# A change to a kernel

A Trainium2 kernel in raw Bass. Each change is traced through the code before it is run; then its result is given, and at the end why.

## The inputs

From the reference program:

~~~python
kernel_name = 'mk_prb_d2_jaxref_r8_49e8df'
~~~

The reference program's inputs, by name, type and shape:

~~~text
L0_attn_x: float32 [16, 256, 128]
L0_attn_Wqkv: float32 [384, 128]
L0_attn_Wout: float32 [128, 128]
L0_ffn_wg: float32 [128, 8]
L0_ffn_W: float32 [8, 128, 128]
L0_ffn_b: float32 [8, 128]
L1_attn_Wqkv: float32 [384, 128]
L1_attn_bqkv: float32 [384]
L1_attn_Wout: float32 [128, 128]
L1_attn_bout: float32 [128]
L1_attn_Wgate: float32 [128, 128]
L1_attn_bgate: float32 [128]
L1_attn_pos_bias: float32 [38, 16]
L1_ffn_gate_w: float32 [128, 8]
L1_ffn_gate_b: float32 [8]
L1_ffn_w1: float32 [8, 128, 512]
L1_ffn_b1: float32 [8, 512]
L1_ffn_w2: float32 [8, 512, 128]
L1_ffn_b2: float32 [8, 128]
L1_ffn_ws1: float32 [128, 512]
L1_ffn_bs1: float32 [512]
L1_ffn_ws2: float32 [512, 128]
L1_ffn_bs2: float32 [128]
~~~

## The kernel

This version passes the check below. Parts that the changes do not touch are left out, as marked.

~~~python
from contextlib import ExitStack
import concourse.bass as bass
from concourse import mybir
F32 = mybir.dt.float32
BF16 = mybir.dt.bfloat16
I32 = mybir.dt.int32
ALU = mybir.AluOpType
ACT = mybir.ActivationFunctionType
AX = mybir.AxisListType
P = 128
B, T, D = 16, 256, 128
H, DK = 16, 8
NT = B * T // P
ST = 4
NS = NT // ST
SC = ST * P
E = 8
# ... lines 18 to 22 left out
SCALE = DK ** -0.5
CLIP_HI = 22026.465794806718
CLIP_LO = 4.5399929762484854e-05
BLK = 64
NB = T // BLK
PAIRS = H // 2
VW = 32
UNITS = 5
VB = 4
TWO_ONES = 1.0019378662109375
# ... lines 33 to 38 left out
HID = 512
HC = HID // P
SLOTS = 2 * P
BLOCKS = 2 * B * T // SLOTS + E
# ... lines 43 to 46 left out
def build(nc, x, wqkv0, wout0, wg0, w_exp0, b_exp0, wqkv1, bqkv1, wout1, bout1, wgate1, bgate1, pos_bias,
# ... lines 48 to 55 left out
    with ctx:
        def sb(name, shape, dt=F32):
            return ctx.enter_context(nc.sbuf_tensor(name, shape, dt))
        def sem(name):
            return ctx.enter_context(nc.semaphore(name))
        X = sb("X", [P, NT, D])
        XN = sb("XN", [P, NT, D])
        logit0 = sb("logit0", [P, NT, E])
        ident = sb("ident", [P, P])
        ident16 = sb("ident16", [P, P], BF16)
        two_ident = sb("two_ident", [P, BLK], BF16)
        cap = sb("cap", [P, 2 * T])
# ... lines 68 to 79 stand in the diff
        ones_sq = sb("ones_sq", [P, P])
        rank8 = sb("rank8", [P, E])
        TW = PAIRS * T
# ... lines 83 to 89 left out
        at, block_bufs = 2 * TW, {}
# ... lines 91 to 120 left out
        acc = [sb(f"acc{i}", [P, ST, D]) for i in range(2)]
# ... lines 122 to 125 left out
        rt = [routes[:, i * NT * E:(i + 1) * NT * E].rearrange("p (t e) -> p t e", e=E) for i in range(3)]
        rt += [xstat[:, i * NT * E:(i + 1) * NT * E].rearrange("p (t e) -> p t e", e=E) for i in range(2)]
# ... lines 128 to 134 stand in the diff
        mrest = sb("mrest", [P, NB, PAIRS])
        mparts = sb("mparts", [P, NB, 3, PAIRS], BF16)
        mT = sb("mT", [3 * PAIRS, 2, T], BF16)
        wT0 = sb("wT0", [P, 4, P])
        wv0 = sb("wv0", [P, P + E])
# ... lines 140 to 147 left out
        XNT = sb("XNT", [P, NS * SC])
# ... lines 149 to 153 left out
        ks = [sb(f"ks{u}", [P, PAIRS, SC], BF16) for u in range(2)]
        vals = [sb(f"vals{u}", [P, NB, PAIRS, VW]) for u in range(VB)]
# ... lines 156 to 161 left out
        ungated = heads_T[:, 0].rearrange("p q r -> p (q r)")
        heads = sb("heads", [P, T])
        psS = [ctx.enter_context(nc.psum_tensor(f"psS{i}", [P, 2, 512], F32)) for i in range(2)]
        psN = [ctx.enter_context(nc.psum_tensor(f"psN{i}", [P, 512], F32)) for i in range(2)]
        psA = ctx.enter_context(nc.psum_tensor("psA", [P, 512], F32))
        psB = ctx.enter_context(nc.psum_tensor("psB", [P, 512], F32))
        x_first, x_rest, x_last = sem("x_first"), sem("x_rest"), sem("x_last")
        w_in, wt_ps, wt_done, consts = sem("w_in"), sem("wt_ps"), sem("wt_done"), sem("consts")
        stat_done, mom_done, var_done, pow_done = sem("stat_done"), sem("mom_done"), sem("var_done"), sem("pow_done")
        newt, xn_done, xn_turned, xnT_done = sem("newt"), sem("xn_done"), sem("xn_turned"), sem("xnT_done")
        q_ps, k_ps, v_ps = sem("q_ps"), sem("k_ps"), sem("v_ps")
        hi_done, rest_done, mid_done, lo_done = sem("hi_done"), sem("rest_done"), sem("mid_done"), sem("lo_done")
        v_out, logits_out = sem("v_out"), sem("logits_out")
# ... lines 175 to 178 left out
        rden_done, heads_done, out_ps, x_done = sem("rden_done"), sem("heads_done"), sem("out_ps"), sem("x_done")
        stored = [sem("stored0"), sem("stored1")]
        masks_done, ones_done = sem("masks_done"), sem("ones_done")
        late_in, later_in, wt1_ps, wt1_done = sem("late_in"), sem("later_in"), sem("wt1_ps"), sem("wt1_done")
        lines_done, lines_in = sem("lines_done"), sem("lines_in")
        key_table_in, query_table_in, pos_in = sem("key_table_in"), sem("query_table_in"), sem("pos_in")
        table_step, cap_done, m_in = sem("table_step"), sem("cap_done"), sem("m_in")
# ... lines 186 to 198 stand in the diff
        x_in, w2_in, y_stored, picked_in = ([sem(f"{n}{u}") for u in range(2)] for n in ("x_in", "w2_in", "y_stored", "picked_in"))
# ... lines 200 to 206 left out
        logits_ps, normal_at = sem("logits_ps"), sem("normal_at")
# ... lines 208 to 218 left out
        def normal_T(step, start=0, width=SC):
# ... lines 220 to 222 left out
        def spread_over(t, pattern):
            return bass.AP(tensor=t[:].tensor, offset=t[:].offset, ap=pattern)
# ... lines 225 to 227 left out
        def _(sp):
# ... lines 229 to 236 left out
            def late(dst, src):
                sp.dma_start(dst, src).then_inc(late_in, 16)
            def later(dst, src):
                sp.dma_start(dst, src).then_inc(later_in, 16)
# ... lines 241 to 247 left out
            for c in range(2):
                sp.dma_start(brow[E * HC + HC + c:E * HC + HC + c + 1, :].rearrange("c (a d n) -> c a d n", a=2, d=DK),
# ... lines 250 to 255 stand in the diff
                        sp.wait_ge(done, count)
                        first, copies, stride = PLACES[w][i]
                        for h2 in range(2):
                            sp.dma_start(bass.AP(tensor=scr.tensor,
                                                 offset=scr.offset + (P * (step % 2) + BLK * h2 + DK * first) * PAIRS * SC,
                                                 ap=[[SC, BLK], [DK * stride * PAIRS * SC, copies], [1, SC]]),
                                         bass.AP(tensor=parts[w][:].tensor,
                                                 offset=parts[w][BLK * h2:BLK * (h2 + 1), i, :].offset,
                                                 ap=[[3 * SC, BLK], [0, copies], [1, SC]])).then_inc(scratch_in, 16)
                sp.wait_ge(scratch_in, 192 * (step + 1))
# ... lines 266 to 271 stand in the diff
                        sp.dma_start(to[step % 2][rows].rearrange("r a t -> r (a t)"), scr[step % 2, rows, :]).then_inc(qk_in[step % 2], 16)
            def load_maxima(m):
                sp.wait_ge(negT_done, m + 1)
# ... lines 275 to 288 left out
            def fill_slots(first, rows):
                sp.dma_start(x_slots[first:first + rows, :].rearrange("(p a) d -> p (a d)", p=P),
# ... lines 291 to 301 stand in the diff
            later(ws2_sb[:], ws2.rearrange("(c p) n -> p c n", p=P))
# ... lines 303 to 384 left out
        def _(pool):
# ... lines 386 to 403 left out
            pool.memset(bdiag1[:], 0.0)
# ... lines 405 to 430 stand in the diff
                pool.wait_ge(key_table_in, 32)
# ... lines 432 to 460 left out
            def gather0(at):
# ... lines 462 to 466 left out
                for t in range(ST):
                    pool.indirect_dma_start(acc[at % 2][:, t, :], None, y_slots0,
                                            bass.IndirectOffsetOnAxis(ap=slots0_from[:, at * ST + t:at * ST + t + 1], axis=0))\
# ... lines 470 to 476 stand in the diff
                elif s + 2 < NS and s not in (3, 4):
# ... lines 478 to 542 left out
        def _(dve):
# ... lines 544 to 546 left out
            def moments_of(step):
                for t in range(ST):
                    dve.bn_stats(stats[:, t, :], tokens(step, t)).then_inc(stat_done, 1)
                dve.wait_ge(stat_done, (step + 1) * ST)
                dve.memset(unused[:, 8:9], 0.0)
                for t in range(ST):
                    dve.bn_aggr(moments[:, t, :], stats[:, t, :]).then_inc(mom_done, 1)
                dve.wait_ge(mom_done, (step + 1) * ST)
                dve.tensor_scalar(var_eps[:], moments[:, :, 1], EPS, None, ALU.add).then_inc(var_done, 1)
            def normalise(step):
                dve.wait_ge(pow_done, step + 1)
                dve.tensor_tensor(newton[:], rstd0[:], rstd0[:], ALU.mult).then_inc(newt, 1)
                dve.wait_ge(newt, 4 * step + 1)
                dve.tensor_tensor(newton[:], newton[:], var_eps[:], ALU.mult).then_inc(newt, 1)
                dve.wait_ge(newt, 4 * step + 2)
                dve.tensor_scalar(newton[:], newton[:], -0.5, 1.5, ALU.mult, ALU.add).then_inc(newt, 1)
                dve.wait_ge(newt, 4 * step + 3)
                if step >= 2:
                    dve.wait_ge(xn_done, step - 1)
                dve.tensor_tensor(rstd[:, step % 2], rstd0[:], newton[:], ALU.mult).then_inc(newt, 1)
                dve.wait_ge(newt, 4 * step + 4)
                dve.scalar_tensor_tensor(out=shift[:, step % 2], in0=moments[:, :, 0], scalar=-1.0, in1=rstd[:, step % 2],
                                         op0=ALU.mult, op1=ALU.mult).then_inc(normal_at, 1)
# ... lines 570 to 586 left out
            def finish(u, n):
# ... lines 588 to 592 left out
                for a in range(2):
                    dve.tensor_tensor(divided[:, :, a], heads_T[:, a, :, 0:2 * DK].rearrange("p q (h d) -> p q h d", d=DK),
                                      bass.AP(tensor=rden[:].tensor, offset=rden[:, :, a, :].offset,
                                              ap=[[T // 8, P], [4, T // 32], [1, 2], [0, DK]]), ALU.mult).then_inc(divided_done, 1)
                dve.wait_ge(divided_done, 2 * n + 2)
                turned = divided[:].rearrange("p q a h d -> p (q a h d)")
                if layer[0]:
                    dve.transpose(ungated, turned).then_inc(ungated_done, 1)
# ... lines 601 to 608 stand in the diff
                    dve.transpose(heads[:], turned).then_inc(heads_done, 1)
            def add_out(n):
                dve.wait_ge(out_ps, n + 1)
                ps = psB if n % 2 else psA
                dst = X[:, 2 * (n % B):2 * (n % B) + 2, :]
                dve.tensor_tensor(dst, dst, ps[:, 0:2 * D].rearrange("p (t d) -> p t d", t=2), ALU.add).then_inc(x_done, 1)
# ... lines 615 to 620 stand in the diff
                    for h in range(2):
                        dve.memset(vals[u][rows, :, :, 2 * DK + h:2 * DK + h + 1], float(h == h2))
# ... lines 623 to 630 stand in the diff
            dve.memset(comb[:, NT:, :], 0.0)
# ... lines 632 to 639 left out
            for n in range(run, len(OFFSETS)):
                dve.tensor_copy(lines[:, 1, here + OFFSETS[n]:here + OFFSETS[n] + 1], pbT[:, n:n + 1])
# ... lines 642 to 655 stand in the diff
                for _, at in PAIR_BLOCKS:
# ... lines 657 to 663 stand in the diff
                dve.wait_ge(routing, count[0])
# ... lines 665 to 672 left out
            def places(a, b, n_loc):
                dve.wait_ge(loc_ps, n_loc)
                dve.memset(rt[a][:, 0, :], 0.0)
                dve.tensor_copy(totals_last[:], totals[:, NT - 1, :])
                link(dve.tensor_copy(rt[a][:, 1:NT, :], totals[:, 0:NT - 1, :]))
                k = 1
                while k < NT:
                    dve.tensor_copy(rt[b][:, 0:k, :], rt[a][:, 0:k, :])
                    link(dve.tensor_tensor(rt[b][:, k:NT, :], rt[a][:, k:NT, :], rt[a][:, 0:NT - k, :], ALU.add))
                    a, b, k = b, a, 2 * k
# ... lines 683 to 690 stand in the diff
                link(dve.tensor_tensor(rt[1], logit0[:], wide3(rs[0]), ALU.subtract))
                assert count[0] == SHIFTED_AT
            def weights0():
# ... lines 694 to 702 stand in the diff
                link(dve.tensor_tensor(rt[b], rt[b], spread_over(slot0_of, [[E, P], [0, NT], [1, E]]), ALU.add))
                link(dve.tensor_tensor(rt[b], rt[b], rt[0], ALU.mult))
                link(dve.tensor_reduce(out=rs[0][:], in_=rt[b], axis=AX.X, op=ALU.add))
                dve.tensor_copy(slots0_from[:], rs[0][:])
                dve.tensor_tensor(gate0[:], kept[:], rs[2][:], ALU.mult)
                link(dve.tensor_scalar(rs[1][:], kept[:], -1.0, 1.0, ALU.mult, ALU.add))
                link(dve.tensor_tensor(rs[1][:], rs[1][:], token[:], ALU.mult))
                link(dve.tensor_tensor(rs[0][:], rs[0][:], rs[1][:], ALU.add))
                dve.tensor_copy(slots0_at[:], rs[0][:]).then_inc(slots0_done, 1)
# ... lines 712 to 721 left out
            def stream(at):
                dve.wait_ge(yg_in[at % 2], 64 * (at // 2 + 1))
                for t in range(ST):
                    tile = X[:, at * ST + t, :]
                    last = dve.scalar_tensor_tensor(out=tile, in0=acc[at % 2][:, t, :], scalar=gate0[:, at * ST + t:at * ST + t + 1],
# ... lines 727 to 751 stand in the diff
                clip(n, 0)
                if n >= 2:
# ... lines 754 to 764 stand in the diff
# ... lines 765 to 768 left out
# ... lines 769 to 778 stand in the diff
                if 0 <= e < E:
# ... lines 780 to 804 stand in the diff
            layer[0] = 1
# ... lines 806 to 858 left out
            moments_of(NS + 2)
# ... lines 860 to 868 stand in the diff
                link(dve.scalar_tensor_tensor(out=rt[1].rearrange("p t e -> p (t e)"), in0=rt[0].rearrange("p t e -> p (t e)"),
                                              scalar=-1e38, in1=logit0[:].rearrange("p t e -> p (t e)"), op0=ALU.mult, op1=ALU.add))
# ... lines 871 to 916 left out
            def body1(s, first, last):
                n = 2 * s
                at = s - NS
                for u in range(2):
                    ranks = not (last and u)
                    m = n + u + 1 - B
                    ahead = NS + 2 * at + 3 + u
                    if ranks:
                        maxima(m, 0)
                        maxima(m, 1)
                    add_bias(n + u, 0)
                    if u == 0 and at == 4:
# ... lines 929 to 936 left out
# ... lines 937 to 942 stand in the diff
# ... lines 943 to 1041 left out
        def _(act):
# ... lines 1043 to 1051 left out
            def turn(step):
                act.wait_ge(xn_turned, step + 1)
                act.activation(normal_T(step), psA[:], ACT.Copy).then_inc(xnT_done, 1)
            def normalise(step):
                act.wait_ge(normal_at, step + 1)
                for t in range(ST):
                    last = act.activation(normal_tile(step, t), X[:, step % NS * ST + t, :], ACT.Identity,
                                          scale=rstd[:, step % 2, t:t + 1], bias=shift[:, step % 2, t:t + 1])
                last.then_inc(xn_done, 1)
            def project(step, first):
# ... lines 1062 to 1071 left out
                else:
                    act.activation(parts["k"][:, 0, :], psB[:], ACT.Copy).then_inc(hi_done, 1)
            def values_out(step):
                for u, ps in enumerate((psB, psA) if layer[0] else (psA, psB)):
                    n = 2 * step + u
                    act.wait_ge(v_ps, n + 1)
# ... lines 1078 to 1092 stand in the diff
                    act.wait_ge(y0_ps, e - 1)
                act.activation(x0T[e % 2], (psA if e % 4 < 2 else psB)[:], ACT.Copy).then_inc(x0_done, 1)
            def exps(n, i):
# ... lines 1096 to 1098 left out
                act.activation(probs[i].rearrange("p (a c) -> p a c", a=2), psS[(UNITS * n + i) % 2][:], ACT.Exp,
                               scale=SCALE).then_inc(exp_done, 1)
            layer = [0]
# ... lines 1102 to 1104 left out
            normalise(1)
# ... lines 1106 to 1115 stand in the diff
            act.activation(w0T[:, 4:8, :].rearrange("p c d -> p (c d)"), psB[:], ACT.Copy).then_inc(wt1_done, 1)
            act.wait_ge(wt1_ps, 3)
            for c in range(2):
                act.activation(wT1[:, c, :].rearrange("p (a d n) -> p n a d", a=2, d=DK),
                               psA[:, c * P:(c + 1) * P].rearrange("p (n a d) -> p n a d", n=PAIRS, a=2), ACT.Copy,
                               scale=1.0 if c else SCALE)
            act.activation(wT1[:, 2, :], psA[:, 2 * P:3 * P], ACT.Copy)
            act.activation(wT1[:, 3, :], psA[:, 3 * P:4 * P], ACT.Copy, scale=0.5).then_inc(wt1_done, 1)
            act.activation(wv1[:, 0:P].rearrange("p (a n d) -> p a n d", a=2, n=PAIRS),
                           psA[:, 2 * P:3 * P].rearrange("p (n a d) -> p a n d", a=2, n=PAIRS), ACT.Copy).then_inc(wt1_done, 1)
# ... lines 1126 to 1132 stand in the diff
            def body(s, first, last):
# ... lines 1134 to 1161 stand in the diff
                    values_out(s + 1)
# ... lines 1163 to 1170 stand in the diff
                if 0 <= e < E:
# ... lines 1172 to 1174 left out
            def combT_out(n):
# ... lines 1176 to 1178 left out
                act.activation(combT[0:4 * E, :], psA[0:4 * E, 0:P], ACT.Copy).then_inc(combT_done, 1)
            def gate_out(step):
# ... lines 1181 to 1187 stand in the diff
                    act.wait_ge(m_in, 32 * m)
                ps = psB if m % 2 == 0 else psA
                act.activation(mT[:].rearrange("r h (b i) -> r h b i", b=NB),
                               ps[0:3 * PAIRS, :].rearrange("r (b h i) -> r h b i", b=NB, h=2), ACT.Copy).then_inc(negT_done, 1)
# ... lines 1192 to 1204 left out
            def body1(s, first, last):
                n = 2 * s
                at = s - NS
                if at in (1, 2):
# ... lines 1209 to 1216 stand in the diff
                if s + 2 < 2 * NS:
# ... lines 1218 to 1264 left out
        def _(pe):
# ... lines 1266 to 1270 left out
            def turn(step):
                pe.wait_ge(xn_done, step + 1)
                for t in range(ST):
                    last = pe.transpose(psA[:, t * P:(t + 1) * P], normal_tile(step, t), ident[:])
                last.then_inc(xn_turned, 1)
            def project(step):
                pe.wait_ge(xnT_done, step + 1)
# ... lines 1278 to 1307 stand in the diff
                qb, kb, t0 = qs[n // 2 % 2], ks[n // 2 % 2], n % 2 * T
# ... lines 1309 to 1361 left out
            layer = [0]
# ... lines 1363 to 1366 left out
            values_read(1)
# ... lines 1368 to 1379 stand in the diff
            pe.wait_ge(rest_done, 4)
            for e in range(4):
                last = pe.transpose(psB[:, e * P:(e + 1) * P], acc[1][:, e, :], ident[:])
            last.then_inc(wt1_ps, 1)
            pe.wait_ge(wt1_done, 1)
            for c in range(4):
                last = pe.transpose(psA[:, c * P:(c + 1) * P], wraw1[:, c, :], ident[:])
# ... lines 1387 to 1393 stand in the diff
            pe.wait_ge(masks_done, 3)
            def count_tokens(chosen):
                flat = chosen.rearrange("p t e -> p (t e)")
                pe.matmul(psB[:, 0:NT * E], upper[:], flat, start=True, stop=True)
                pe.matmul(psB[:, NT * E:2 * NT * E], ones_sq[:], flat, start=True, stop=True).then_inc(loc_ps, 1)
# ... lines 1399 to 1411 left out
            def body(s, first, last):
                n = 2 * s
# ... lines 1414 to 1422 stand in the diff
                if n:
# ... lines 1424 to 1426 left out
                if n:
                    pe.wait_ge(x_done, n - 1)
# ... lines 1429 to 1450 stand in the diff
                score(n, 4)
                if n:
                    pe.wait_ge(rest_done, 2 * min(s + 2, NS - 1) + 2)
                    out_project(1, n - 1)
                if experts:
                    pe.wait_ge(heads_done, n)
                    expert(e)
                    pe.wait_ge(rest_done, 2 * min(s + 2, NS - 1) + 1)
# ... lines 1459 to 1470 stand in the diff
                    values(s + 1)
                score(n + 1, 3)
                if experts:
                    pe.wait_ge(y0_done, e + 2)
# ... lines 1475 to 1491 stand in the diff
                    expert(e + 2)
# ... lines 1493 to 1557 left out
            def gate(step):
                pe.matmul(psA[:], wT1[:, 4, :], normal_T(step), start=True, stop=True).then_inc(gate_ps, 1)
            def values1(step):
                for u, ps in ((0, psB), (1, psA)):
                    if u == 0:
# ... lines 1563 to 1577 stand in the diff
            out_project(1, B - 1)
            layer[0] = 1
            pe.wait_ge(x_done, B)
# ... lines 1581 to 1588 left out
            def body1(s, first, last):
# ... lines 1590 to 1593 left out
                if not first:
                    weigh(n - 1, 1)
# ... lines 1596 to 1609 stand in the diff
                if not first:
                    weigh(n - 1, 2)
# ... lines 1612 to 1618 stand in the diff
                rank(m + 1, 3)
# ... lines 1620 to 1640 left out
                score1(n + 1, 1)
# ... lines 1642 to 1647 stand in the diff
                    count_tokens(rt[1])
# ... lines 1649 to 1654 left out
# ... lines 1655 to 1660 stand in the diff
                    pe.wait_ge(routing, PLACED1_AT)
# ... lines 1662 to 1747 left out
~~~

## The check

Each version is built for the chip and then run in the instruction-level simulator with its race detector on. The run must end, and the outputs must be finite and agree with the reference within bounds. A version can fail by a data race, a semaphore race, a deadlock, NaN or inf, wrong values, a read of memory that it has not written, or a refusal by the build. The simulator fills memory that was never written with NaN and refuses most reads of bytes that still belong to an earlier tile. The race detector takes semaphore waits and drains, with what follows from them, as order. Queue order serves between TensorE's matmuls and transposes, except in the row-tile case below; on another engine it does not order a compute instruction's write after an earlier compute instruction's read, whatever the distance. It also counts as data races, when nothing orders them, two engines on one PSUM bank and 32-partition quadrant, reads included; two matmuls from different row tiles of one tiling mode into one bank and quadrant; and two Pool instructions in which different Q7 cores both read or both write the same 16 partitions, the cores being counted from each operand's start partition. A wait on an engine's compute instruction covers its earlier compute instructions. Most reads of SBUF or PSUM bytes last written under another tensor's name are refused, padding included.

## Change 1, to the kernel above

~~~diff
--- before.py
+++ after.py
@@ -68,12 +68,8 @@
         wT1 = sb("wT1", [P, 5, P])
         wv1 = sb("wv1", [P, P + E])
         w0T = sb("w0T", [P, E, P])
-        bcol = sb("bcol", [P, E * HC + HC + 3])
+        bcol = sb("bcol", [P, E * HC + HC + 4])
         bqkg = sb("bqkg", [P, 3])
-        bias_f = sb("bias_f", [3, 4, 2, BLK])
-        bias_b = sb("bias_b", [3, 2, 2, BLK], BF16)
-        bias_v = sb("bias_v", [3, 2, NB, BLK], BF16)
-        ones3 = sb("ones3", [3, BLK], BF16)
         bias_g = sb("bias_g", [P, E])
         bdiag1 = sb("bdiag1", [4 * E + 2, ST, D])
         upper = sb("upper", [P, P])
@@ -128,7 +124,7 @@
         wraw1 = routes[:, 0:5 * P].rearrange("p (c n) -> p c n", c=5)
         rs = [sb(f"rs{i}", [P, NT]) for i in range(4)]
         eg = [sb(f"eg{u}", [P, SC]) for u in range(3)]
-        brow = eg[0][0:E * HC + HC + 3, 0:P]
+        brow = eg[0][0:E * HC + HC + 4, 0:P]
         unused = sb("unused", [P, 9])
         granules = sb("granules", [P, UNITS * 16])
         smax = sb("smax", [P, NB, PAIRS])
@@ -186,13 +182,13 @@
         routing, loc_ps, route_exp, comb_done = sem("routing"), sem("loc_ps"), sem("route_exp"), sem("comb_done")
         comb_s_done, combT_ps, combT_done = sem("comb_s_done"), sem("combT_ps"), sem("combT_done")
         bias_ps = sem("bias_ps")
-        gate_ps, eg_out = sem("gate_ps"), sem("eg_out")
+        gate_ps, gate_read, eg_out = sem("gate_ps"), sem("gate_read"), sem("eg_out")
         ranked, maxed, neg_done, negT_ps, negT_done = sem("ranked"), sem("maxed"), sem("neg_done"), sem("negT_ps"), sem("negT_done")
         neg_step, lined, bias_added = sem("neg_step"), sem("lined"), sem("bias_added")
         combined, bias_step = sem("combined"), sem("bias_step")
-        ONEHOT_AT, SHIFTED_AT, PLACED_AT, BOTH_AT, SECOND_AT, PLACED1_AT = 5, 6, 15, 37, 38, 45
+        ONEHOT_AT, SHIFTED_AT, PLACED_AT, BOTH_AT, SECOND_AT, PLACED1_AT = 6, 7, 16, 38, 39, 46
         WT1 = 5
-        LATE, LATER = 10, 18
+        LATE, LATER = 11, 16
         biased = sem("biased")
         slots_done, table_done = sem("slots_done"), sem("table_done")
         spare_in, slots_in = sem("spare_in"), sem("slots_in")
@@ -250,6 +246,7 @@
                              bqkv1[c * P:(c + 1) * P].rearrange("(c n a d) -> c a d n", c=1, n=PAIRS, a=2),
                              allow_slow_non_contiguous=True).then_inc(late_in, 16)
             late(brow[E * HC + HC + 2:E * HC + HC + 3, :], bgate1.rearrange("(c p) -> c p", p=P))
+            late(brow[E * HC + HC + 3:E * HC + HC + 4, :], bqkv1[2 * P:3 * P].rearrange("(c p) -> c p", p=P))
             def spread(step):
                 for w, scr, n in (("q", scr_q, 0), ("k", scr_k, 1)):
                     for i, (done, count) in enumerate(((hi_done, 2 * step + n + 1), (mid_done, 2 * step + n + 1), (lo_done, 2 * step + n + 1))):
@@ -266,6 +263,8 @@
             def load(step):
                 if step >= 2:
                     sp.wait_ge(scored, 2 * UNITS * (step - 1))
+                else:
+                    sp.wait_ge(consts, 5)
                 for scr, to in ((scr_q, qs), (scr_k, ks)):
                     for h2 in range(2):
                         rows = slice(BLK * h2, BLK * h2 + HROWS)
@@ -291,11 +290,7 @@
                              x_rows[0:rows, :].rearrange("(p a) d -> p (a d)", p=P)).then_inc(spare_in, 16)
             sp.wait_ge(lines_done, 1)
             sp.dma_start(scr_line.rearrange("a h c -> h a c"), lines).then_inc(lines_in, 16)
-            sp.wait_ge(consts, 5)
             sp.dma_start(b0_all, b_exp0.rearrange("(a e) d -> a (e d)", a=1).to_broadcast([P, E * D])).then_inc(b0_in, 16)
-            for h2 in range(2):
-                later(bias_f[:, 0, h2, :].rearrange("a (b d) -> a b d", d=DK),
-                      bass.AP(tensor=bqkv1.tensor, offset=bqkv1.offset + 2 * P + DK * h2, ap=[[0, 3], [2 * DK, PAIRS], [1, DK]]))
             later(bias_g[:], gate_b.rearrange("(a n) -> a n", a=1).to_broadcast([P, E]))
             later(wv1[:, P:P + E], gate_w)
             later(ws1_sb[:], ws1)
@@ -405,26 +400,25 @@
             def power(step):
                 pool.wait_ge(var_done, step + 1)
                 pool.tensor_tensor(rstd0[:], var_eps[:], minus_half[:], ALU.pow).then_inc(pow_done, 1)
-            pool.wait_ge(consts, 4)
-            power(0)
-            pool.wait_ge(xn_done, 1)
-            for u in range(VB):
-                pool.memset(vals[u][:, :, :, 0:2 * DK], 0.0)
-                pool.memset(vals[u][:, :, :, 2 * DK + 2:VW], 0.0)
-            for u in range(2):
-                last = pool.memset(ks[u][:].rearrange("p a t -> p (a t)").bitcast(F32), TWO_ONES)
-            last.then_inc(consts, 1)
             def low(step):
                 for n, w in enumerate("qk"):
                     pool.wait_ge(rest_done, 2 * step + n + 1)
                     pool.tensor_copy(parts[w][:, 1, :], rest[w][:]).then_inc(mid_done, 1)
                     pool.wait_ge(mid_done, 2 * step + n + 1)
                     pool.tensor_tensor(parts[w][:, 2, :], rest[w][:], parts[w][:, 1, :], ALU.subtract).then_inc(lo_done, 1)
+            pool.wait_ge(consts, 4)
+            power(0)
+            power(1)
             low(0)
-            power(1)
+            for u in range(2):
+                last = pool.memset(ks[u][:].rearrange("p a t -> p (a t)").bitcast(F32), TWO_ONES)
+            last.then_inc(consts, 1)
+            for u in range(VB):
+                pool.memset(vals[u][:, :, :, 0:2 * DK], 0.0)
+                last = pool.memset(vals[u][:, :, :, 2 * DK + 2:VW], 0.0)
+            last.then_inc(consts, 1)
             low(1)
-            for step in range(2, 5):
-                power(step)
+            power(2)
             def backward(t):
                 return bass.AP(tensor=t.tensor, offset=t.offset + T - 1, ap=[t.ap[0], [T, PAIRS], [-1, T]])
             def split_key_table():
@@ -470,7 +464,8 @@
                         .then_inc(yg_in[at % 2], 16)
             def body(s, first, last):
                 if s == 0:
-                    power(5)
+                    for step in range(3, 6):
+                        power(step)
                     low(2)
                     power(6)
                     power(7)
@@ -601,8 +596,8 @@
                     dve.wait_ge(ungated_done, n + 1 - B)
                     dve.wait_ge(eg_out, n // 2 - NS + 1)
                     dve.wait_ge(out_ps, n)
-                    dve.scalar_tensor_tensor(out=heads[:], in0=eg[n // 2 % 3][:, u * T:(u + 1) * T], scalar=1.0, in1=ungated,
-                                             op0=ALU.add, op1=ALU.mult).then_inc(heads_done, 1)
+                    dve.scalar_tensor_tensor(out=heads[:], in0=ungated, scalar=bcol[:, E * HC + HC + 3:E * HC + HC + 4],
+                                             in1=eg[n // 2 % 3][:, u * T:(u + 1) * T], op0=ALU.add, op1=ALU.mult).then_inc(heads_done, 1)
                 else:
                     if n:
                         dve.wait_ge(out_ps, n)
@@ -615,6 +610,9 @@
             dve.wait_ge(x_first, 16)
             moments_of(0)
             normalise(0)
+            dve.wait_ge(x_rest, 16)
+            moments_of(1)
+            normalise(1)
             for u in range(VB):
                 for h2 in range(2):
                     rows = slice(BLK * h2, BLK * (h2 + 1))
@@ -623,8 +621,8 @@
             dve.wait_ge(masks_done, 1)
             for h2 in range(2):
                 rows = slice(BLK * h2, BLK * (h2 + 1))
-                dve.tensor_copy(two_ident[rows, :], ident[rows, rows])
-            dve.memset(ones3[:], 1.0).then_inc(ones_done, 1)
+                last = dve.tensor_copy(two_ident[rows, :], ident[rows, rows])
+            last.then_inc(ones_done, 1)
             for e in range(E):
                 last = dve.memset(rank8[:, e:e + 1], float(E - e))
             dve.memset(combT[4 * E:4 * E + 2, :], 1.0)
@@ -642,14 +640,10 @@
                 last = dve.tensor_copy(lines[:, 0, back - OFFSETS[n]:back - OFFSETS[n] + 1], pbT[:, n:n + 1])
             last.then_inc(lines_done, 1)
             split(0)
-            dve.wait_ge(x_rest, 16)
-            moments_of(1)
-            normalise(1)
             split(1)
             dve.wait_ge(x_last, 16)
-            for step in range(2, 5):
-                moments_of(step)
-                normalise(step)
+            moments_of(2)
+            normalise(2)
             dve.wait_ge(cap_done, 1)
             for h2 in range(2):
                 rows = slice(BLK * h2, BLK * (h2 + 1))
@@ -657,7 +651,7 @@
                     last = dve.tensor_copy(cap[rows, at:at + BLK], triangle[rows, rows])
             last.then_inc(cap_done, 1)
             dve.wait_ge(cap_done, 2)
-            count = [0]
+            count, where = [0], [0, 0]
             def link(instruction):
                 count[0] += 1
                 instruction.then_inc(routing, 1)
@@ -683,8 +677,19 @@
                 link(dve.tensor_tensor(rt[b], psB[:, 0:NT * E].rearrange("p (t e) -> p t e", e=E), rt[a], ALU.add))
                 return a, b
             totals = psB[:, NT * E:2 * NT * E].rearrange("p (t e) -> p t e", e=E)
+            def turn_logits():
+                dve.wait_ge(logits_ps, layer[0] + 1)
+                for r, ps in enumerate((psA, psB)):
+                    last = dve.transpose(acc[r][:].rearrange("p t d -> p (t d)"), ps[:])
+                last.then_inc(logits_out, 1)
+                dve.wait_ge(logits_out, layer[0] + 1)
+            def half_logits(r):
+                return acc[r][:].rearrange("p t (a e) -> p (t a) e", e=32)[:, :, 0:E]
             def choose0():
-                dve.wait_ge(logits_out, 1)
+                dve.wait_ge(wt1_ps, 4)
+                for r in range(2):
+                    last = dve.tensor_copy(logit0[:, NT // 2 * r:NT // 2 * (r + 1), :], half_logits(r))
+                link(last)
                 link(dve.tensor_reduce(out=rs[0][:], in_=logit0[:], axis=AX.X, op=ALU.max))
                 first_of(rt[0], rs[0], logit0[:])
                 assert count[0] == ONEHOT_AT
@@ -694,9 +699,11 @@
                 dve.wait_ge(route_exp, 1)
                 link(dve.tensor_reduce(out=rs[1][:], in_=rt[1], axis=AX.X, op=ALU.add))
                 link(dve.reciprocal(rs[2][:], rs[1][:]))
+            def places0():
+                where[:] = places(1, 2, 1)
+                assert count[0] == PLACED_AT
             def slots0():
-                a, b = places(1, 2, 1)
-                assert count[0] == PLACED_AT
+                a, b = where
                 link(dve.tensor_scalar(rt[a], rt[b], float(CAP), None, ALU.is_lt))
                 link(dve.tensor_tensor(rt[0], rt[a], rt[0], ALU.mult))
                 link(dve.tensor_reduce(out=kept[:], in_=rt[0], axis=AX.X, op=ALU.add))
@@ -727,25 +734,6 @@
                                                     in1=tile, op0=ALU.mult, op1=ALU.add)
                 last.then_inc(streamed, 1)
                 dve.wait_ge(streamed, at + 1)
-            def split_bias():
-                dve.wait_ge(later_in, 16 * LATER)
-                dve.tensor_copy(bias_b[:, 0], bias_f[:, 0]).then_inc(bias_step, 1)
-                dve.wait_ge(bias_step, 1)
-                dve.tensor_tensor(bias_f[:, 1], bias_f[:, 0], bias_b[:, 0], ALU.subtract).then_inc(bias_step, 1)
-                dve.wait_ge(bias_step, 2)
-                dve.tensor_copy(bias_b[:, 1], bias_f[:, 1]).then_inc(bias_step, 1)
-                dve.wait_ge(bias_step, 3)
-                dve.tensor_tensor(bias_f[:, 2], bias_f[:, 1], bias_b[:, 1], ALU.subtract).then_inc(bias_step, 1)
-                dve.tensor_scalar(bias_f[:, 3], bias_b[:, 0], ident[0:3, 0:1], None, ALU.mult).then_inc(bias_step, 1)
-                dve.wait_ge(bias_step, 5)
-                dve.scalar_tensor_tensor(out=bias_f[:, 0], in0=bias_b[:, 1], scalar=ident[0:3, 1:2], in1=bias_f[:, 3],
-                                         op0=ALU.mult, op1=ALU.add).then_inc(bias_step, 1)
-                dve.wait_ge(bias_step, 6)
-                dve.scalar_tensor_tensor(out=bias_f[:, 3], in0=bias_f[:, 2], scalar=ident[0:3, 2:3], in1=bias_f[:, 0],
-                                         op0=ALU.mult, op1=ALU.add).then_inc(bias_step, 1)
-                dve.wait_ge(bias_step, 7)
-                dve.tensor_copy(bias_v[:], bass.AP(tensor=bias_f[:].tensor, offset=bias_f[:, 3].offset,
-                                                   ap=[[8 * BLK, 3], [BLK, 2], [0, NB], [1, BLK]])).then_inc(ones_done, 1)
             def body(s, first, last):
                 n = 2 * s
                 e = AT_ONCE * (s - FIRST_EXPERTS)
@@ -754,11 +742,17 @@
                     add_out(n - 2)
                 if e > 0:
                     add_bias0(e - 2)
+                if s == 0:
+                    moments_of(3)
+                    normalise(3)
                 clip(n, 1)
                 if n:
                     finish(1, n - 1)
                 if e > 0:
                     add_bias0(e - 1)
+                if s == 0:
+                    moments_of(4)
+                    normalise(4)
                 clip(n, 2)
                 if s == 0:
                     moments_of(5)
@@ -769,10 +763,8 @@
                 if s == 0:
                     normalise(5)
                     moments_of(6)
-                if s == 1:
-                    split_bias()
                 if s == 2:
-                    choose0()
+                    weights0()
                 clip(n + 1, 0)
                 if n:
                     add_out(n - 1)
@@ -780,25 +772,29 @@
                     add_bias0(e)
                 clip(n + 1, 1)
                 finish(0, n)
-                if s == 2:
-                    weights0()
                 if 0 <= e < E:
                     add_bias0(e + 1)
+                if s == 2:
+                    places0()
                 clip(n + 1, 2)
                 if s == 0:
                     normalise(6)
                     moments_of(7)
+                if s == 2:
+                    slots0()
                 clip(n + 1, 3)
                 if s == 0:
                     normalise(7)
+                if s == 1:
+                    turn_logits()
                 if last:
                     stream(0)
                     moments_of(NS)
                 clip(n + 1, 4)
                 if last:
                     normalise(NS)
-                if s == 2:
-                    slots0()
+                if s == 1:
+                    choose0()
             steps(body)
             add_out(B - 2)
             finish(1, B - 1)
@@ -860,9 +856,11 @@
             normalise(NS + 2)
             dve.wait_ge(table_step, 1)
             def choose_first():
-                dve.wait_ge(logits_out, 2)
                 dve.wait_ge(later_in, 16 * LATER)
-                link(dve.tensor_tensor(logit0[:], logit0[:], spread_over(bias_g, [[E, P], [0, NT], [1, E]]), ALU.add))
+                for r in range(2):
+                    last = dve.tensor_tensor(logit0[:, NT // 2 * r:NT // 2 * (r + 1), :], half_logits(r),
+                                             spread_over(bias_g, [[E, P], [0, NT // 2], [1, E]]), ALU.add)
+                link(last)
                 link(dve.tensor_reduce(out=rs[0][:], in_=logit0[:], axis=AX.X, op=ALU.max))
                 first_of(rt[0], rs[0], logit0[:])
             def choose_second():
@@ -937,6 +935,7 @@
                     if ranks:
                         maxima(m, 3)
                     if u and at == 3:
+                        turn_logits()
                         choose_first()
                     if u and at == 4:
                         places1()
@@ -1078,15 +1077,12 @@
                     if n >= VB:
                         act.wait_ge(weighed, 3 * (n - VB) + 3)
                     else:
-                        act.wait_ge(consts, 5)
+                        act.wait_ge(consts, 6)
                     for h2 in range(2):
                         rows = slice(BLK * h2, BLK * (h2 + 1))
                         at = vals[n % VB][rows, :, :, DK * h2:DK * (h2 + 1)]
                         last = act.activation(at, ps[rows, 0:T].rearrange("p (b a d) -> p b a d", b=NB, d=DK), ACT.Copy)
                     last.then_inc(v_out, 1)
-            def logits_read():
-                act.wait_ge(logits_ps, layer[0] + 1)
-                act.activation(logit0[:].rearrange("p t e -> p (t e)"), psA[:, 0:NT * E], ACT.Copy).then_inc(logits_out, 1)
             def take_expert(e):
                 act.wait_ge(x0_turned, e + 1)
                 if e >= 2:
@@ -1106,10 +1102,7 @@
             values_out(0)
             turn(1)
             project(1, False)
-            for step in range(2, 4):
-                normalise(step)
-                turn(step)
-            normalise(4)
+            normalise(2)
             act.wait_ge(wt1_ps, 1)
             act.activation(w0T[:, 0:4, :].rearrange("p c d -> p (c d)"), psA[:], ACT.Copy).then_inc(wt1_done, 1)
             act.wait_ge(wt1_ps, 2)
@@ -1126,7 +1119,7 @@
             act.wait_ge(wt1_ps, 4)
             act.activation(wT1[:, 4, :], psB[:, 0:P], ACT.Copy)
             nb = E * HC + HC
-            act.activation(bcol[:], psB[:, P:P + nb + 3], ACT.Copy)
+            act.activation(bcol[:], psB[:, P:P + nb + 4], ACT.Copy)
             act.activation(bqkg[:, 0:1], psB[:, P + nb:P + nb + 1], ACT.Copy, scale=SCALE)
             act.activation(bqkg[:, 1:2], psB[:, P + nb + 1:P + nb + 2], ACT.Copy)
             act.activation(bqkg[:, 2:3], psB[:, P + nb + 2:P + nb + 3], ACT.Copy, scale=0.5).then_inc(wt1_done, 1)
@@ -1134,28 +1127,34 @@
                 n = 2 * s
                 e = AT_ONCE * (s - FIRST_EXPERTS)
                 exps(n, 0)
+                if s == 0:
+                    turn(2)
+                    normalise(3)
                 if s == 1:
                     normalise(7)
                 exps(n, 1)
+                if s == 0:
+                    turn(3)
+                    normalise(4)
                 exps(n, 2)
                 if s < 2:
                     turn(2 * s + 4)
-                if s == 2:
-                    logits_read()
                 if 0 <= e < E:
                     take_expert(e)
                 exps(n, 3)
+                if s == 1:
+                    turn(7)
                 if s + 2 < NS:
                     project(s + 2, False)
                 exps(n, 4)
+                if s == 2:
+                    act.wait_ge(routing, SHIFTED_AT)
+                    act.activation(rt[1], rt[1], ACT.Exp).then_inc(route_exp, 1)
                 if 0 <= e < E:
                     take_expert(e + 1)
                 exps(n + 1, 0)
                 if s == 0:
                     normalise(5)
-                if s == 2:
-                    act.wait_ge(routing, SHIFTED_AT)
-                    act.activation(rt[1], rt[1], ACT.Exp).then_inc(route_exp, 1)
                 exps(n + 1, 1)
                 exps(n + 1, 2)
                 if not last:
@@ -1163,8 +1162,8 @@
                 exps(n + 1, 3)
                 if s == 0:
                     normalise(6)
-                if s < 2:
-                    turn(2 * s + 5)
+                if s == 0:
+                    turn(5)
                 if 0 <= e < E:
                     take_expert(e + 2)
                 exps(n + 1, 4)
@@ -1181,7 +1180,9 @@
                 act.wait_ge(gate_ps, step - NS + 1)
                 if step >= NS + 3:
                     act.wait_ge(heads_done, 2 * step - 4)
-                act.activation(eg[step % 3][:], psA[:], ACT.Tanh, scale=0.5, bias=bqkg[:, 2:3]).then_inc(eg_out, 1)
+                act.activation(eg[step % 3][:], psA[:], ACT.Tanh, scale=0.5, bias=bqkg[:, 2:3]).then_inc(gate_read, 1)
+                act.wait_ge(gate_read, step - NS + 1)
+                act.activation(eg[step % 3][:], eg[step % 3][:], ACT.Identity, bias=ones_sq[:, 0:1]).then_inc(eg_out, 1)
             def maxima_out(m):
                 act.wait_ge(negT_ps, m + 1)
                 if m:
@@ -1209,8 +1210,6 @@
                     normalise(NS + 2 * at + 2)
                 if at < 3:
                     turn(NS + 2 * at + 2)
-                if at == 3:
-                    logits_read()
                 if not last:
                     gate_out(s + 1)
                 exps1(n, 0)
@@ -1278,30 +1277,27 @@
                 w = wT1 if layer[0] else wT0
                 pe.matmul(psA[:], w[:, 0, :], normal_T(step), start=True, stop=True).then_inc(q_ps, 1)
                 pe.matmul(psB[:], w[:, 1, :], normal_T(step), start=True, stop=True).then_inc(k_ps, 1)
-            def value_product(step, u, ps, wv, biased_too):
-                for h2 in range(2):
-                    rows = slice(BLK * h2, BLK * (h2 + 1))
-                    if biased_too:
-                        pe.matmul(ps[rows, 0:T], ones3[:], bias_v[:, h2].rearrange("a b d -> a (b d)"), start=True, stop=False,
-                                  skip_group_check=True)
+            def value_product(step, u, ps, wv):
                 for b in range(NB):
                     for h2 in range(2):
                         at = u * T + b * BLK
                         last = pe.matmul(ps[BLK * h2:BLK * (h2 + 1), b * BLK:(b + 1) * BLK], normal_T(step, at, BLK),
-                                         wv[:, h2 * BLK:(h2 + 1) * BLK], start=(b == 0 and not biased_too), stop=True,
-                                         skip_group_check=True)
+                                         wv[:, h2 * BLK:(h2 + 1) * BLK], start=(b == 0), stop=True, skip_group_check=True)
                 last.then_inc(v_ps, 1)
             def logits(wv):
-                for t in range(NT):
-                    last = pe.matmul(psA[:, E * t:E * (t + 1)], XNT[:, t * P:(t + 1) * P], wv[:, P:P + E], start=(t == 0), stop=True,
-                                     skip_group_check=True)
+                for r, ps in enumerate((psA, psB)):
+                    for g in range(4):
+                        at = r * NT // 2 * P + 32 * g
+                        last = pe.matmul(ps[32 * g:32 * g + E, :], wv[:, P:P + E],
+                                         bass.AP(tensor=XNT[:].tensor, offset=XNT[:, at:at + 1].offset,
+                                                 ap=[[NS * SC, P], [P, NT // 2], [1, 32]]), start=True, stop=True, skip_group_check=True)
                 last.then_inc(logits_ps, 1)
             def values(step):
                 for u, ps in ((0, psA), (1, psB)):
                     pe.wait_ge(rest_done, 2 * min(step + (step > 0), NS - 1) + u + 1)
                     if u and step > 1:
                         pe.wait_ge(x_done, 2 * step - 2)
-                    value_product(step, u, ps, wv0, False)
+                    value_product(step, u, ps, wv0)
             def values_read(n):
                 pe.wait_ge(v_out, n)
             def score_unit(n, i, ps, rows, done):
@@ -1368,12 +1364,8 @@
             turn(1)
             values_read(2)
             project(1)
+            pe.wait_ge(late_in, 16 * LATE)
             pe.wait_ge(rest_done, 3)
-            turn(2)
-            pe.wait_ge(xnT_done, 3)
-            turn(3)
-            pe.wait_ge(late_in, 16 * LATE)
-            pe.wait_ge(xnT_done, 4)
             for e in range(4):
                 last = pe.transpose(psA[:, e * P:(e + 1) * P], acc[0][:, e, :], ident[:])
             last.then_inc(wt1_ps, 1)
@@ -1387,7 +1379,7 @@
             last.then_inc(wt1_ps, 1)
             pe.wait_ge(wt1_done, 2)
             pe.transpose(psB[:, 0:P], wraw1[:, 4, :], ident[:])
-            nb = E * HC + HC + 3
+            nb = E * HC + HC + 4
             pe.transpose(psB[:, P:P + nb], brow, ident[0:nb, 0:nb]).then_inc(wt1_ps, 1)
             pe.wait_ge(wt1_done, WT1)
             pe.wait_ge(ones_done, 1)
@@ -1414,9 +1406,14 @@
                 e = AT_ONCE * (s - FIRST_EXPERTS)
                 experts = 0 <= e < E
                 score(n, 0)
+                if s == 0:
+                    turn(2)
                 if n:
                     weigh(n - 1, 1)
                 score(n, 1)
+                if s == 0:
+                    pe.wait_ge(xnT_done, 3)
+                    turn(3)
                 if e > 0:
                     pe.wait_ge(y0_done, e - 1)
                     expert(e - 1)
@@ -1429,22 +1426,20 @@
                 if s < 2:
                     pe.wait_ge(xnT_done, 2 * s + 4)
                     turn(2 * s + 4)
-                if s == 2:
-                    pe.wait_ge(xnT_done, NS)
-                    logits(wv0)
                 if experts:
                     turn_expert(e)
                 score(n, 3)
+                if s == 1:
+                    pe.wait_ge(xnT_done, 7)
+                    turn(7)
                 if e > 0:
                     pe.wait_ge(y0_done, e)
                 weigh(n, 0)
                 if s + 2 < NS:
-                    if s < 2:
-                        pe.wait_ge(xnT_done, 2 * s + 5)
-                    if s == 2:
-                        pe.wait_ge(logits_out, 1)
-                    if s == 3:
-                        pe.wait_ge(routing, PLACED_AT)
+                    if s == 0:
+                        pe.wait_ge(xnT_done, 5)
+                    if s == 1:
+                        pe.wait_ge(xnT_done, 8)
                     if experts:
                         pe.wait_ge(x0_done, e + 1)
                     project(s + 2)
@@ -1459,12 +1454,18 @@
                     turn_expert(e + 1)
                 score(n + 1, 0)
                 weigh(n, 1)
+                if s == 2:
+                    pe.wait_ge(x_done, n)
+                    pe.wait_ge(routing, ONEHOT_AT)
+                    count_tokens(rt[0])
                 score(n + 1, 1)
                 if experts:
                     pe.wait_ge(y0_done, e + 1)
                     expert(e + 1)
                 weigh(n, 2)
                 score(n + 1, 2)
+                if s == 2:
+                    pe.wait_ge(routing, PLACED_AT)
                 if not last:
                     if experts:
                         pe.wait_ge(x0_done, e + 2)
@@ -1475,17 +1476,18 @@
                 weigh(n + 1, 0)
                 if not last:
                     values_read(n + 4)
-                if s < 2:
-                    turn(2 * s + 5)
-                if s == 2:
-                    pe.wait_ge(routing, ONEHOT_AT)
-                    count_tokens(rt[0])
+                if s == 0:
+                    turn(5)
+                if s == 1:
+                    logits(wv0)
                 if experts:
                     pe.wait_ge(x_done, n)
                     turn_expert(e + 2)
                 score(n + 1, 4)
-                if s < 2:
-                    pe.wait_ge(xnT_done, 2 * s + 6)
+                if s == 0:
+                    pe.wait_ge(xnT_done, 6)
+                if s == 1:
+                    pe.wait_ge(logits_out, 1)
                 out_project(0, n)
                 if experts:
                     pe.wait_ge(heads_done, n + 1)
@@ -1563,15 +1565,14 @@
                         pe.wait_ge(rest_done, 2 * min(step + (step > NS), 2 * NS - 1) + 2)
                     else:
                         pe.wait_ge(rest_done, 2 * min(step + (step > NS), 2 * NS - 1) + 1)
-                    value_product(step, u, ps, wv1, True)
+                    value_product(step, u, ps, wv1)
             pe.wait_ge(wt1_done, WT1)
             pe.wait_ge(later_in, 16 * LATER)
-            pe.wait_ge(ones_done, 2)
             pe.wait_ge(x_done, B - 1)
             turn(NS)
             pe.wait_ge(xnT_done, NS + 1)
             gate(NS)
-            pe.wait_ge(eg_out, 1)
+            pe.wait_ge(gate_read, 1)
             project(NS)
             layer[0] = 0
             pe.wait_ge(rest_done, 2 * NS + 2)
@@ -1596,14 +1597,11 @@
                     pe.wait_ge(x_done, n - 1)
                 if at < 3:
                     turn(NS + 2 * at + 2)
-                if at == 3:
-                    pe.wait_ge(xnT_done, 2 * NS)
-                    logits(wv1)
                 rank(m + 1, 1)
                 if at < 3:
                     pe.wait_ge(xnT_done, NS + 2 * at + 3)
                 if at == 3:
-                    pe.wait_ge(logits_out, 2)
+                    pe.wait_ge(xnT_done, 2 * NS)
                 if not last:
                     gate(s + 1)
                 score1(n, 0)
@@ -1612,7 +1610,7 @@
                 rank(m + 1, 2)
                 pe.wait_ge(negT_done, m + 1)
                 if not last:
-                    pe.wait_ge(eg_out, s + 2 - NS)
+                    pe.wait_ge(gate_read, s + 2 - NS)
                 if s + 2 < 2 * NS:
                     project(s + 2)
                 score1(n, 1)
@@ -1642,6 +1640,11 @@
                 if at < 3:
                     pe.wait_ge(negT_done, m + 2)
                     turn(NS + 2 * at + 3)
+                if at == 3:
+                    pe.wait_ge(negT_done, m + 2)
+                    pe.wait_ge(x_done, n)
+                    values_read(n + 4)
+                    logits(wv1)
                 if at == 4:
                     pe.wait_ge(x_done, n)
                     pe.wait_ge(routing, BOTH_AT)
@@ -1655,6 +1658,8 @@
                 pe.wait_ge(negT_done, m + 2)
                 if at < 3:
                     pe.wait_ge(xnT_done, NS + 2 * at + 4)
+                if at == 3:
+                    pe.wait_ge(logits_out, 2)
                 out_project(0, n)
                 weigh(n + 1, 0)
                 if at == 4:
~~~

### Trace

1. Hunks in order.
- `bcol` widens to 40 columns; `bias_f`, `bias_b`, `bias_v` and `ones3` go. `brow` becomes 40 rows of `eg[0]`.
- New semaphore `gate_read`; routing constants each +1; `LATE` 11, `LATER` 16.
- SP: one more `late`; `load` waits `consts` 5 for steps 0 and 1; the earlier `consts` wait and two `later` loads go.
- Pool: `power(1)` and `low(0)` come before the `ks` memset (`consts` 5) and `vals` memsets (`consts` 6); powers 3 and 4 move into body 0.
- DVE: the V bias moves into `finish`; step 1 moments come earlier, steps 3 and 4 move into body 0. `turn_logits` goes PSUM to `acc`; `choose0`, `weights0`, `places0` and `slots0` are respread; `split_bias` goes.
- ACT: `consts` 6; turns and normalises move; `logits_read` goes; `gate_out` gains an Identity pass.
- PE: bias matmuls go; `logits` is reoriented into psA and psB; turns, counts and waits move.

2. Counts. Late loads 10+1=11; later loads 18-2=16. `choose0` gains one `link(last)`, so ONEHOT is 6 and SHIFTED 7. `weights0` adds 2 (9), and `places` adds 1, five for k=1,2,4,8,16, and 1, giving 16 = PLACED_AT. `choose_first` still has one link for its add, so the later constants shift by one only. `ones_done` reaches 1 on the last `two_ident` copy, and the wait for 2 is removed.

3. Start of Pool: is there a cycle through `consts` 6? ACT's `values_out(0)` waits for it. Pool reaches it after `low(0)`, which needs `rest_done` 2 from DVE `split(0)`, which needs the hi copies of project 0, ahead of `values_out(0)` on ACT. DVE gets there after `normalise(1)`, needing `pow_done` 2, and `power(1)` precedes `low(0)`. So no cycle. `low(1)` needs `split(1)`, which precedes `moments_of(2)` and `power(2)`.

4. Does step 1 overwrite step 0's statistics too soon? `bn_aggr` rewrites `moments`, which the `shift` instruction reads with no direct wait. `dve.wait_ge(stat_done, (step + 1) * ST)` waits on later DVE instructions, and that covers it. `power(1)` rewrites `rstd0` after `var_done` 2, which also follows DVE's step 0 reads.

5. `ks`: DMA loads after the memset are ordered by `sp.wait_ge(consts, 5)` inside `load`. `vals`: ACT waits 6. DVE's ones go to columns 16 and 17, which Pool skips. Removing the wait ahead of the `b0_all` DMA matters only if that buffer shares bytes with something Pool touches; its declaration is left out.

6. Body 0 turns. PE: score(0,0), turn(2), score(0,1), `xnT_done` 3, turn(3), then `xnT_done` 4 and turn(4). ACT: exps 0, turn(2), normalise(3), exps 1, turn(3), normalise(4), exps 2, turn(4). DVE: clip 0, moments and normalise 3, clip 1, then 4. Pool supplies powers 3 to 5 before `low(2)`. Each wait points to earlier work. psA before turn(2) was released by `pe.wait_ge(wt1_done, WT1)`. Body 1: turn(6), `xnT_done` 7, turn(7), `xnT_done` 8, project(3), matching ACT's turn(7) before its project.

7. New logits layout. `wv[:, P:P + E]` is stationary, M=8; the moving pattern is 16 tiles by 32 tokens = 512 columns; output starts at partition 32g. The 32x32 block transpose puts row e of quadrant g, column 32t+j at partition 32g+j, column 32t+e. `half_logits` splits 4x128 into 16x32 and takes the first 8. Tile 16r+t, token 32g+j: right. Rows 8 to 31 of each quadrant are read as well. Are they unwritten? Projections wrote all 128x512 of both banks, and `first_mm` clears bits, not data, as the Trainium skill's PSUM page states. They are finite and discarded.

8. Banks for layer 0 logits (s=1, n=2). psA and psB last held values(2), read under `values_read(6)`; psB's out_project(1,1) was released by `x_done` 2 inside `values`. DVE reads after `logits_ps` 1. The next PE writer is out_project(0,2), behind `pe.wait_ge(logits_out, 1)`. `experts` cannot be live at s=1, as slots are formed at s=2. `acc` held raw weights; their transposes precede `logits` on PE. `rt` over `wraw1` is guarded by `wt1_ps` 4.

9. Body 2. ACT's exp waits routing 7, finished at the end of DVE's body 1. `count_tokens` waits `x_done` 4, freeing psB of out_project(1,3). DVE's `places0` reads psB after `loc_ps` 1; PE waits PLACED_AT before values(3) can write. DVE needs weigh(4,2) for `finish(0, n)`, which PE issues before that wait. `slots0` reads no PSUM in the printed lines, so moving it after psB's release is harmless.

10. Layer 1 logits at at=3. `logits(wv1)` waits `negT_done` m+2, `x_done` n and v_out n+4. The position of `values1` is left out; `count_tokens` at at=4 uses psB at this very point and holds it until PLACED1, so no psB writer fits in the lines before `out_project(0, n)`. Could out_project's wait on `logits_out` 2 deadlock with DVE's preceding `maxima(m, 3)`? At at=4, `places1` follows the same maxima and gates PLACED1, with only out_project and weigh(n+1,0) printed between. The ranks must therefore be issued earlier. An `add_out(n)` on DVE ahead of `turn_logits` would close a cycle, but `x_done` n-1 in the first half and n in the second fit add_out(n-2) and add_out(n-1). Those DVE lines are left out. `acc` is free: streams ran out with step NS+7's moments at at=2.

11. Gate. Tanh increments `gate_read`, ACT waits on it, then Identity adds `ones_sq` in place and increments `eg_out`. PE needs only psA released: `gate_read` suffices. DVE waits `eg_out`, so it reads 1+tanh. PE's `masks_done` 3 wait precedes all this and reaches ACT through PE's later increments. `heads` = (ungated + bias)*(1+tanh); softmax weights sum to one, so adding the V bias after division is the same value. The natural row order matches the gate's column, which comes from the same row of transposes. Column 39 is `E*HC+HC+3`; the copy of nb+4=40 columns writes it. Both SBUF tensors and the scalar start in quadrant 0.

12. Weighing. No fault is established by the printed lines. The riskiest new access is DVE's transposing read of psA and psB, closed by `logits_ps` before it and `logits_out` before out_project. Residual doubts are `b0_all`'s bytes and the order of `values1` in unseen lines; a deadlock at at=3 would be the first alternative. The forecast is a pass.

Verdict before the run: it passes the check (chance of passing: 77 in 100).

### Result

The version passed the check. It also gave the right result on a Trainium2 chip.

## Why change 1 passed

A near version failed with a data race:

~~~text
PsumBankConflict: PSUM bank conflict (core 0): PE WRITE(psB) and the earlier Activation READ(psB) both use PSUM bank 7, partitions 0-31, and nothing orders them: the earlier instruction is Activation instruction #303 and engine PE is only synchronized with Activation instructions through #302.
Prior Instruction I-5081 : ACT Activation wait:S[m_in]>=192 out=[dt.bfloat16@mT_set:[[512, 24], [1, 512]]] in=[dt.float32@psB_set:[[512, 24], [64, 2], [128, 4], [1, 64]], 0, 1, 0] func=ActivationFunctionType.Copy  update:S[negT_done]++1
[cut]
~~~

From that version to this one:

~~~diff
--- before.py
+++ after.py
@@ -922,6 +922,4 @@
                     if ranks:
                         maxima(m, 0)
-                        if u == 0 and at == 3:
-                            turn_logits()
                         maxima(m, 1)
                     add_bias(n + u, 0)
@@ -938,4 +936,5 @@
                         maxima(m, 3)
                     if u and at == 3:
+                        turn_logits()
                         choose_first()
                     if u and at == 4:
@@ -1599,13 +1598,9 @@
                 if at < 3:
                     turn(NS + 2 * at + 2)
-                if at == 3:
-                    pe.wait_ge(xnT_done, 2 * NS)
-                    pe.wait_ge(rest_done, 2 * (s + 1) + 2)
-                    logits(wv1)
                 rank(m + 1, 1)
                 if at < 3:
                     pe.wait_ge(xnT_done, NS + 2 * at + 3)
                 if at == 3:
-                    pe.wait_ge(logits_out, 2)
+                    pe.wait_ge(xnT_done, 2 * NS)
                 if not last:
                     gate(s + 1)
@@ -1646,4 +1641,9 @@
                     pe.wait_ge(negT_done, m + 2)
                     turn(NS + 2 * at + 3)
+                if at == 3:
+                    pe.wait_ge(negT_done, m + 2)
+                    pe.wait_ge(x_done, n)
+                    values_read(n + 4)
+                    logits(wv1)
                 if at == 4:
                     pe.wait_ge(x_done, n)
@@ -1659,4 +1659,6 @@
                 if at < 3:
                     pe.wait_ge(xnT_done, NS + 2 * at + 4)
+                if at == 3:
+                    pe.wait_ge(logits_out, 2)
                 out_project(0, n)
                 weigh(n + 1, 0)
~~~

The place most easily broken is layer 1's `logits(wv1)`, which now fills both psA and psB. Before the change it wrote only psA, and at `at == 3` it stood ahead of `pe.wait_ge(negT_done, m + 1)`.

The near version kept that early place. The waits printed ahead of it there, on `x_done`, `xnT_done` and `rest_done`, do not cover Activation's `mT` copy. Its message shows Activation's copy into `mT` from psB still unordered. `m_in>=192` is 32·6, so this is the copy of maxima m=6, and an even m reads psB. It raises `negT_done` to 7. PE was synchronized only through #302, and the copy is #303.

In this version `logits(wv1)` stands in the second half, after `pe.wait_ge(negT_done, m + 2)`. With PE's m likely 6 (22−16; its assignment is left out), that wait needs 8 and covers the psB copy of m=6 and the psA copy of m=7. `x_done` n and `values_read(n + 4)` order the residual addition and the value copies.

The rule is the check's: two engines on one bank and 32-partition quadrant need an order. The Trainium skill's PSUM page makes such a collision a hardware error. The near version on a chip: not run.

The trace in hindsight. Step 10 decided the case: it lists "`negT_done` m+2, `x_done` n and v_out n+4" in front of `logits(wv1)`, and recounted at n=22 the last is 26. It did not say whose read the first wait protects: Activation's `mT` copies from psB and psA. Step 12 ranked DVE's transposing read as riskiest; the near version failed instead on a PE write after an Activation read.

Step 10 rested on a guess about `values1`, and step 5 on the unseen `b0_all` bytes; step 8's claim about `experts` leans on an unseen constant. The pass settles the `at == 3` deadlock doubt and finds no race on `b0_all` under the checker. Step 2's counts 7+2+7=16, and LATE 11 and LATER 16, hold.

To carry over. When a matmul result grows from one PSUM bank to two, list each other engine's last read of the added bank, and check that a wait on that read's completion stands before the new write.
